# A change to a kernel

A Trainium2 kernel in raw Bass. Each change is traced through the code before it is run; then its result is given, and at the end why.

## The inputs

From the reference program:

~~~python
kernel_name = 'mk_gnn_resnorm_d4_gnn_r32_5a6bf7'
~~~

The reference program's inputs, by name, type and shape:

~~~text
x: float32 [3125, 128]
src: int32 [100000]
dst: int32 [100000]
edge_attr_64: float32 [100000, 64]
edge_type_32: int32 [100000]
edge_type_500: int32 [100000]
L0_gnn_rel_embedding: float32 [500, 128]
L0_gnn_W_e1: float32 [128, 384]
L0_gnn_W_e2: float32 [1, 128]
L1_gnn_Wq: float32 [128, 128]
L1_gnn_bq: float32 [128]
L1_gnn_Wk: float32 [128, 128]
L1_gnn_bk: float32 [128]
L1_gnn_Wv: float32 [128, 128]
L1_gnn_bv: float32 [128]
L1_gnn_We: float32 [64, 128]
L1_gnn_Wskip: float32 [128, 128]
L1_gnn_bskip: float32 [128]
L1_gnn_g1: float32 [128]
L1_gnn_b1: float32 [128]
L1_gnn_g2: float32 [128]
L1_gnn_b2: float32 [128]
L1_gnn_Wf1: float32 [128, 512]
L1_gnn_bf1: float32 [512]
L1_gnn_Wf2: float32 [512, 128]
L1_gnn_bf2: float32 [128]
L2_gnn_W_r: float32 [32, 128, 128]
L2_gnn_Wq_w: float32 [128, 128]
L2_gnn_Wq_b: float32 [128]
L2_gnn_Wk_w: float32 [384, 128]
L2_gnn_Wk_b: float32 [128]
L2_gnn_rule_emb: float32 [100, 128]
L2_gnn_bias: float32 [128]
L2_gnn_ln_gamma: float32 [128]
L2_gnn_ln_beta: float32 [128]
L2_gnn_rule_ids: int32 [4]
L3_gnn_W1_l: float32 [128, 128]
L3_gnn_W1_r: float32 [128, 128]
L3_gnn_att1: float32 [4, 32]
L3_gnn_b1: float32 [128]
L3_gnn_W2_l: float32 [128, 128]
L3_gnn_W2_r: float32 [128, 128]
L3_gnn_att2: float32 [4, 32]
L3_gnn_b2: float32 [128]
~~~

## The kernel

This version passes the check below. Parts that the changes do not touch are left out, as marked.

~~~python
import concourse.bass as bass
from concourse import mybir
from contextlib import ExitStack, contextmanager
F32, BF16 = mybir.dt.float32, mybir.dt.bfloat16
I32, U32, U16, U8 = mybir.dt.int32, mybir.dt.uint32, mybir.dt.uint16, mybir.dt.uint8
ALU = mybir.AluOpType
ACT = mybir.ActivationFunctionType
AX = mybir.AxisListType
ENG = mybir.EngineType
P = 128
N, E, D = 3125, 100000, 128
NT = (N + P - 1) // P
NPAD = NT * P
NLAST = N - (NT - 1) * P
RELS, TYPES = 500, 32
ED = 64
ROWS = 125
ECOL = E // ROWS
PAIR = 2 * P
U = 4
C = 16
HD = 8
G = 2 * -(-((E + (PAIR - 1) * NT) // PAIR) // C)
SEQ = G * P
# ... lines 25 to 39 left out
LQ = 164
class Count:
    def __init__(self, sem):
        self.sem, self.n = sem, 0
    def inc(self, ins, k=1):
        ins.then_inc(self.sem, k)
        self.n += k
    def wait(self, eng):
        eng.wait_ge(self.sem, self.n)
    def link(self, eng, ins):
        self.inc(ins)
        self.wait(eng)
# ... lines 52 to 56 left out
    def inc(self, ins):
        ins.then_inc(self.count.sem, 1)
        self.k += 1
    def wait(self, eng):
        eng.wait_ge(self.count.sem, self.i * self.per + (self.count.n + self.k))
    def link(self, eng, ins):
        self.inc(ins)
        self.wait(eng)
# ... lines 65 to 69 left out
def bc(ap, axis, n):
    u = ap.unsqueeze(axis)
    shape = list(u.shape)
    shape[axis] = n
    return u.to_broadcast(shape)
def gnn_kernel(nc, A, out):
    ctx = ExitStack()
    with ctx:
        nc_dram = lambda name, shape, dt=F32: nc.dram_tensor("scr_" + name, shape, dt, kind="Internal")
        def sb(name, shape, dt=F32):
            return ctx.enter_context(nc.sbuf_tensor("sb_" + name, shape, dt))
# ... lines 81 to 85 left out
        class Phase:
# ... lines 87 to 90 left out
            def __call__(self, name):
                self.counts.append(Count(self.stack.enter_context(nc.semaphore(name))))
# ... lines 93 to 99 left out
                    def _(sp):
                        for c in self.counts:
                            sp.sem_clear(c.sem)
# ... lines 103 to 106 left out
        d_msg = nc_dram("tab_msg", [NPAD * TYPES, 2 * D])
# ... lines 108 to 110 left out
        X = sb("x", [P, NT, D])
        ACC = sb("acc", [P, NT, W0])
        QT = sb("qt", [P, NT * LQ])
        ident = sb("ident", [P, P])
# ... lines 115 to 117 left out
        ones = sb("ones", [P, P])
# ... lines 119 to 135 left out
        FW = sb("fw", [P, SEQ])
        TT = sb("tt", [P, SEQ])
        KEPT = sb("kept", [P, 4 * G * C])
        signs = sb("signs", [P, 7])
        flips = sb("flips", [P, 7])
        PS = ctx.enter_context(nc.psum_tensor("psum", [P, 8, 512], F32))
        def over(buf, at, shape, dt=F32, parts=P):
# ... lines 143 to 156 left out
        at = Marks()
# ... lines 158 to 202 left out
        LAF = LA[:, :, :, :].rearrange("p g c h -> p (g c h)")
# ... lines 204 to 243 left out
                def _(sp):
                    for t, name in ((dst, "dst"), (kind, "edge_type_32"), (src, "src"), (rel, "edge_type_500")):
                        s_l.inc(sp.dma_start(t, A[name].rearrange("(p c) -> p c", p=ROWS)), 16)
# ... lines 247 to 303 left out
                def _(pe):
                    pe.wait_ge(s_v.sem, at.counted)
                    add_counts(pe, s_pe, NT)
# ... lines 307 to 311 left out
                def _(pool):
                    s_p.inc(pool.iota(ENDS, [[2 * P, BOTH]], base=2 * P - 1 - NILS, channel_multiplier=0,
                                      allow_small_or_imprecise_dtypes=True))
# ... lines 315 to 325 left out
                def _(pe):
                    pe.wait_ge(s_v.sem, 2)
                    add_counts(pe, s_pe, BOTH)
# ... lines 329 to 405 left out
                def _(pool):
                    fetch_attrs(pool, attrs)
                @block.sync
                def _(sp):
                    store_attrs(sp, stores)
# ... lines 411 to 423 left out
                def _(pool):
                    s_p.inc(pool.iota(tile_no, [[1, 8]], base=0, channel_multiplier=8, allow_small_or_imprecise_dtypes=True))
                    fetch_attrs(pool, attrs)
# ... lines 427 to 454 left out
                def _(sp):
                    store_attrs(sp, stores)
                @block.scalar
                def _(act):
                    for h in range(2):
                        act.wait_ge(s_pe.sem, h + 3)
                        s_c.inc(act.activation(to[:, 0, h * 4:(h + 1) * 4, :],
                                               PS[:, 6 + h, 0:4 * Q].rearrange("p (b q) -> p b q", b=4), ACT.Copy))
# ... lines 463 to 542 left out
        def turn(tag, src, dst, wide, attrs=(0, 0), stores=(0, 0)):
# ... lines 544 to 546 left out
            s_here = [sem(f"{tag}_here{h}") for h in range(2)]
# ... lines 548 to 569 left out
                def _(pool):
                    fetch_attrs(pool, attrs)
                @block.sync
                def _(sp):
                    store_attrs(sp, stores)
# ... lines 575 to 597 left out
        both = lambda place, h: place[:, h * P:(h + 1) * P]
# ... lines 599 to 617 left out
                def _(dve):
                    s_v.link(dve, dve.tensor_scalar(keyi, KEYI.rearrange("p c g -> p g c"), 6, None, ALU.logical_shift_right))
                    s_v.inc(dve.tensor_copy(REP.rearrange("p (g c h) -> p g c h", c=C, h=HD), bc(keyi, 3, HD)))
                @block.gpsimd
                def _(pool):
                    fetch_attrs(pool, attrs)
                @block.sync
                def _(sp):
                    store_attrs(sp, stores)
        def repeated_kinds(tag, attrs, stores):
# ... lines 628 to 630 left out
            H = HD // 2
# ... lines 632 to 647 left out
                def _(pool):
                    fetch_attrs(pool, attrs)
                @block.sync
                def _(sp):
                    store_attrs(sp, stores)
        def flags(tag, kinds, attrs, stores):
# ... lines 654 to 656 left out
            up, down = (up4, down4) if kinds else (up8, down8)
# ... lines 658 to 661 left out
                def _(pe):
                    pe.matmul(PS[:, 2, 0:1], up[:, :], keys_of[:, n - 1:n], start=True, stop=True)
                    pe.matmul(PS[:, 2, 1:2], down[:, :], keys_of[:, 0:1], start=True, stop=True).then_inc(s_pe.sem, 1)
# ... lines 665 to 687 left out
                def _(pool):
                    fetch_attrs(pool, attrs)
                @block.sync
                def _(sp):
                    store_attrs(sp, stores)
# ... lines 693 to 698 left out
                def _(dve):
                    for index, w in ((src_i, 1), (prj_i, 3)):
                        s_v.inc(dve.tensor_copy(gc(index), LIST.rearrange("p c g w -> p w g c")[:, w]))
                @block.sync
                def _(sp):
                    store_attrs(sp, stores)
                    attr_kept_all(sp)
        WCAT = over(TT, 0, [512])
        BIAS = over(TT, 512, [512], F32, 1)
# ... lines 708 to 710 left out
        HID = over(LAF, 0, [NT, D])
        def project(tag, src, width, keep, adds, sends, bias=True, attrs=(0, 0), room=0, own=None):
            sem = Phase()
            s_t, s_pe, s_a, s_v = sem(tag + "_t"), sem(tag + "_pe"), sem(tag + "_a"), sem(tag + "_v")
            s_st = [sem(f"{tag}_st{j}") for j in range(5)]
            s_here, s_stored = sem(tag + "_here"), sem(tag + "_stored")
            turns, whole = NT // 5, 16 * len(sends)
            qt = QT[:, 0:NT * (keep + room)].rearrange("p (t q) -> p t q", q=keep + room)[:, :, 0:keep]
            with sem.block() as block:
# ... lines 720 to 736 left out
                def _(pool):
                    fetch_attrs(pool, attrs)
# ... lines 739 to 765 left out
                def _(sp):
                    base = sends[0][0]
                    with sp.Fori(0, turns) as i:
                        for j in range(5):
                            sp.wait_ge(s_v.sem, i * 5 + j + 6)
                            for a, b, table in sends:
                                if table is d_msg:
                                    to = table[:, :].rearrange("(t p r) o -> t p r o", p=P, r=TYPES)[bass.ds(i * 5 + j, 1), :, :, D:2 * D]
# ... lines 774 to 781 left out
        class Norms:
# ... lines 783 to 785 left out
            def norm(self, dve, x, scratch, gamma=None, beta=None):
                v, mean, var = self.s_v, self.mean, self.var
# ... lines 788 to 800 left out
            def roots(self, act):
                for n in self.asked:
                    act.wait_ge(self.s_v.sem, n)
                    act.activation(self.var, self.var, ACT.Sqrt).then_inc(self.s_a.sem, 1)
        row_of = lambda name: A[name].rearrange("(a n) -> a n", a=1)
        rows_of = lambda name: row_of(name).to_broadcast([P, D])
# ... lines 807 to 832 left out
        def tiles_of(eng, which, table, at, n=C, top=NT - 1):
# ... lines 834 to 837 left out
        def scores(tag, kind, table, width, qw):
# ... lines 839 to 843 left out
            s_spill, s_stored = [sem(f"{tag}_spill{k}") for k in range(T)], sem(tag + "_stored")
            s_oh, s_ohT, s_ohc, s_q = (sem(tag + x) for x in ("_oh", "_ohT", "_ohc", "_q"))
            s_v, s_at, s_atc, s_e = sem(tag + "_v"), sem(tag + "_at"), sem(tag + "_atc"), sem(tag + "_e")
            qt = QT[:, 0:NT * qw].rearrange("p (t q) -> p t q", q=qw)
# ... lines 848 to 851 left out
            def turned(b):
                return PS[:, b, 0:U * P // 2].bitcast(BF16).rearrange("p (a d) -> p a d", d=P)
# ... lines 854 to 1038 left out
        def softmax(tag, flag, whole, H, divide, scale=1.0, own=False):
            sem = Phase()
            s_v, s_pe, s_a = sem(tag + "_v"), sem(tag + "_pe"), sem(tag + "_a")
            stages = []
# ... lines 1043 to 1113 left out
                def _(act):
                    act.wait_ge(s_v.sem, at.shifted)
                    act.activation(XS, XS, ACT.Exp, scale=-scale if own else scale).then_inc(s_a.sem, 1)
# ... lines 1117 to 1121 left out
        def aggregate(tag, heads, add, eps=0.0):
# ... lines 1123 to 1134 left out
            M = G // 2
# ... lines 1136 to 1139 left out
            def ready(m, k, e):
                return m * per + (start + (k - 1) * (2 + U) + 1 + e)
            with sem.block() as block:
                @block.vector
                def _(dve):
# ... lines 1145 to 1187 left out
                    to = ACC[:, :, 0:D]
# ... lines 1189 to 1207 left out
                def _(pe):
                    pe.sem_inc(s_sum.sem, T)
                    with pe.Fori(0, M) as m:
                        for k in range(T):
                            pe.wait_ge(s_v.sem, ready(m, k, 1))
# ... lines 1213 to 1219 left out
                def _(act):
                    with act.Fori(0, M) as m:
                        for k in range(T):
                            act.wait_ge(s_sum.sem, m * T + (k - 1 + T))
                            for e in range(2):
# ... lines 1225 to 1229 left out
                                act.activation(hot(nth), places(OHBS, k)[:, e, :, :], ACT.Copy).then_inc(s_oh.sem, 1)
# ... lines 1231 to 1235 left out
                def _(sp):
# ... lines 1237 to 1242 left out
                    with sp.Fori(0, M - 1) as m:
                        for k in range(T):
                            sp.wait_ge(s_v.sem, ready(m, k, 1))
                            sp.sem_inc(s_gate.sem, 1)
                            sp.wait_ge(s_oh.sem, m * (2 * T) + (2 * k + 2))
                            sp.sem_inc(s_gate.sem, 1)
                            load(m + 1, k)
        QT0 = QT[:, 0:NT * (D + 1)].rearrange("p (t q) -> p t q", q=D + 1)
        RELS = over(FW, 5200, [4, W0], F32, ROWS)
        ALPHAS = over(TT, 2400, [NT, P])
        def layer0_tables(attrs, more):
# ... lines 1254 to 1259 left out
            sem = Phase()
            s_l, s_v, s_pe = sem("l0w_l"), sem("l0w_v"), sem("l0w_pe")
            with sem.block() as block:
                @block.sync
                def _(sp):
                    s_l.inc(sp.dma_start(W1, A["L0_gnn_W_e1"].rearrange("d (a f) -> d a f", a=3)), 16)
                    s_l.inc(sp.dma_start(w2, A["L0_gnn_W_e2"].rearrange("a d -> d a")), 16)
                    s_l.inc(sp.dma_start(REL, A["L0_gnn_rel_embedding"].rearrange("(t p) d -> p t d", p=ROWS)), 16)
                @block.gpsimd
                def _(pool):
                    fetch_attrs(pool, attrs)
# ... lines 1271 to 1284 left out
                def _(dve):
                    s_v.inc(dve.memset(BIAS, 0.0))
                    s_v.inc(dve.memset(WCAT, 0.0))
                    s_v.wait(dve)
# ... lines 1289 to 1300 left out
        def source_rows(attrs, stores):
            each = over(XT, 0, [NT, P])
            flat = lambda t: t.rearrange("p t n -> p (t n)")
            sem = Phase()
            s_v, s_pe, s_a = sem("l0r_v"), sem("l0r_pe"), sem("l0r_a")
# ... lines 1306 to 1308 left out
                def _(dve):
                    s_v.inc(dve.tensor_tensor(each, bc(ident[:, :], 1, NT), bc(QT0[:, :, D], 2, P), ALU.mult))
                @block.tensor
                def _(pe):
                    pe.wait_ge(s_v.sem, 1)
                    for b in range(-(-whole // 512)):
                        a, z = b * 512, min(whole, b * 512 + 512)
                        s_pe.inc(pe.matmul(PS[:, b, 0:z - a], ones[:, :], flat(each)[:, a:z], start=True, stop=True))
                @block.gpsimd
                def _(pool):
                    fetch_attrs(pool, attrs)
                @block.sync
                def _(sp):
                    store_attrs(sp, stores)
                @block.scalar
                def _(act):
                    for b in range(-(-whole // 512)):
                        a, z = b * 512, min(whole, b * 512 + 512)
                        act.wait_ge(s_pe.sem, b + 1)
                        s_a.inc(act.activation(flat(ALPHAS)[:, a:z], PS[:, b, 0:z - a], ACT.Copy))
        def layer0_edges(tag):
# ... lines 1330 to 1336 left out
            sem = Phase()
            s_done, s_v, s_oh, s_t, s_tc, s_rel, s_hot, s_sum = (sem(tag + x) for x in
# ... lines 1339 to 1347 left out
            turned = lambda k: PS[:, 4 + k % 2, 0:256].bitcast(BF16)
            with sem.block() as block:
                @block.gpsimd
                def _(pool):
                    def rows(i):
                        for k in range(T):
                            pool.wait_ge(s_done.sem, i * T + k + 1)
                            pool.sem_inc(s_gate.sem, 1)
                            gather(pool, I1[:, k, :], d_dst[:, :], RA[:, k, :, :], s_land[k])
                    pool.sem_inc(attr_kept[SLOTS].sem, 16)
                    with pool.Fori(0, HOSTED) as i:
# ... lines 1359 to 1363 left out
                        pool.sem_inc(attr_gate.sem, 1)
# ... lines 1365 to 1368 left out
                def _(sp):
                    with sp.Fori(0, HOSTED) as i:
                        sp.wait_ge(attr_here[SLOTS].sem, i * (16 * U) + 16 * U)
                        sp.dma_start(d_attr[bass.ds(i, 1), :, C - U:C, :].rearrange("g p c d -> (g p) c d"),
                                     ATTRS[:, SLOTS, :, :]).then_inc(attr_kept[SLOTS].sem, 16)
                @block.vector
                def _(dve):
                    def rel_one_hots(k, at):
                        one_hot(dve, ONE[:, k, :, :], rdl, at).then_inc(s_oh.sem, 1)
                    def add(t, tiles):
                        for j in range(U):
                            acc = ACC[:, bass.ds(tiles[j], 1), :]
                            t.link(dve, dve.tensor_tensor(acc, acc, sums[:, j:j + 1, 0:W0], ALU.add))
# ... lines 1382 to 1388 left out
                    dve.sem_inc(s_v.sem, per)
# ... lines 1390 to 1414 left out
                def _(pe):
                    def turn_one_hots(k):
                        for j in range(U):
                            m = pe.transpose(turned(k)[:, j * P:(j + 1) * P], ONE[:, k, j, :], ident16[:, :])
                        m.then_inc(s_t.sem, 1)
# ... lines 1420 to 1432 left out
                    pe.wait_ge(s_tc.sem, 1)
# ... lines 1434 to 1436 left out
                    with pe.Fori(0, EG) as i:
                        parts = tiles_of(pe, ENG.PE, rbt, i * C + U, C, 3)
                        for k in range(T):
                            pe.wait_ge(s_oh.sem, i * T + k + 3)
                            turn_one_hots((k + 2) % T)
                            pe.wait_ge(s_tc.sem, i * T + k + 2)
# ... lines 1443 to 1448 left out
                def _(act):
                    def copy_one_hots(k):
                        act.activation(ONET[:, k, :, :].rearrange("p a d -> p (a d)"), turned(k), ACT.Copy)\
                           .then_inc(s_tc.sem, 1)
# ... lines 1453 to 1456 left out
                    for k in range(2):
                        act.wait_ge(s_t.sem, k + 1)
                        copy_one_hots(k)
                    s_made.inc(distances(0, 0))
                    with act.Fori(0, EG) as i:
                        t = Step(s_made, i, T * made)
                        for k in range(T):
# ... lines 1464 to 1467 left out
                            for j in range(U):
                                ins = act.activation(HOT[:, k, j, :], HOT[:, k, j, :], ACT.Relu, scale=less[:, j:j + 1],
                                                     bias=weight[:, j:j + 1])
                            ins.then_inc(s_hot.sem, 1)
                            act.wait_ge(s_t.sem, i * T + k + 3)
# ... lines 1473 to 1477 left out
        def layer0_nodes(attrs, stores):
            sem = Phase()
            s_v, s_a = sem("l0f_v"), sem("l0f_a")
            norms = Norms(s_v, s_a)
            S, Z = over(TT, 4200, [NT]), over(TT, 4232, [NT])
            own = over(FW, 0, [NT, D])
            with sem.block() as block:
                @block.vector
                def _(dve):
# ... lines 1487 to 1490 left out
                    v.wait(dve)
# ... lines 1492 to 1494 left out
                    v.link(dve, dve.tensor_tensor(own, own, bc(Z, 2, D), ALU.mult))
                    v.link(dve, dve.tensor_tensor(X[:, :, :], X[:, :, :], own, ALU.add))
                    norms.norm(dve, X[:, :, :], own)
                @block.gpsimd
                def _(pool):
                    fetch_attrs(pool, attrs)
                @block.sync
                def _(sp):
                    store_attrs(sp, stores)
                @block.scalar
                def _(act):
                    norms.roots(act)
        def layer1_tables(attrs):
            sem = Phase()
            s_l, s_v = sem("l1w_l"), sem("l1w_v")
            names = ("q", "k", "v", "skip")
            with sem.block() as block:
                @block.sync
                def _(sp):
                    for n, w in enumerate(names):
                        s_l.inc(sp.dma_start(WCAT[:, n * D:(n + 1) * D], A["L1_gnn_W" + w][:, :]), 16)
                        s_l.inc(sp.dma_start(BIAS[:, n * D:(n + 1) * D], row_of("L1_gnn_b" + w)), 16)
                    s_l.wait(sp)
                @block.vector
                def _(dve):
                    dve.wait_ge(s_l.sem, 128)
                    s_v.inc(dve.tensor_scalar(WCAT[:, 0:D], WCAT[:, 0:D], 0.25, None, ALU.mult))
                    s_v.inc(dve.tensor_scalar(BIAS[:, 0:D], BIAS[:, 0:D], 0.25, None, ALU.mult))
            project("l1p", X, 4 * D, D, (3 * D, 4 * D), [(D, 3 * D, d_kv)], attrs=attrs)
        def layer1():
            sem = Phase()
            s_l = sem("l1e_l")
            with sem.block() as block:
                @block.sync
                def _(sp):
                    s_l.inc(sp.dma_start(WE, A["L1_gnn_We"][:, :]), 16)
                    s_l.wait(sp)
            scores("l1s", "mha", d_kv, 2 * D, D)
            turn("l1ta", from_columns(LAF, True), to_columns(XT, True), True)
# ... lines 1534 to 1632 stand in the diff
            WQ = over(FW, 256, [D])
            WQT = over(FW, 384, [D])
            KM = over(FW, 512, [TYPES + 4])
            HREL = over(FW, 576, [TYPES])
            HRUL = over(FW, 640, [4])
            BQ = over(FW, 656, [1])
# ... lines 1639 to 1658 stand in the diff
                    pool.indirect_dma_start(out=RULE, out_offset=None, in_=A["L2_gnn_rule_emb"][:, :],
                                            in_offset=bass.IndirectOffsetOnAxis(ap=RID, axis=0)).then_inc(s_r.sem, 16)
                    s_r.n += 16
                    s_r.wait(pool)
# ... lines 1663 to 1771 stand in the diff
            turn("l2tb", from_columns(XT, False), to_halves, False)
            ROW2 = over(FW, 3200, [3, D])
            sem = Phase()
            s_l, s_v = sem("l2m_l"), sem("l2m_v")
            with sem.block() as block:
                @block.vector
                def _(dve):
                    al = ALPHA.rearrange("p (g c) -> p g c", c=C)
                    s_v.link(dve, dve.tensor_reduce(al, LA4, AX.X, ALU.add))
                    s_v.inc(dve.tensor_scalar(al, al, 0.25, None, ALU.mult))
            aggregate("l2g", 0, False)
            sem = Phase()
            s_l, s_v, s_a = sem("l2f_l"), sem("l2f_v"), sem("l2f_a")
            norms = Norms(s_v, s_a)
            H = ACC[:, :, 0:D]
            with sem.block() as block:
                @block.sync
                def _(sp):
                    for n, w in enumerate(("bias", "ln_gamma", "ln_beta")):
                        s_l.inc(sp.dma_start(ROW2[:, n, :], rows_of("L2_gnn_" + w)), 16)
                @block.vector
                def _(dve):
                    dve.wait_ge(s_l.sem, 48)
                    s_v.link(dve, dve.tensor_tensor(H, H, bc(ROW2[:, 0, :], 1, NT), ALU.add))
                    norms.norm(dve, H, over(FW, 0, [NT, D]), ROW2[:, 1, :], ROW2[:, 2, :])
                    s_v.link(dve, dve.tensor_scalar(H, H, 0.0, None, ALU.max))
                    s_v.link(dve, dve.tensor_tensor(X[:, :, :], X[:, :, :], H, ALU.add))
                    norms.norm(dve, X[:, :, :], over(FW, 0, [NT, D]))
                @block.scalar
                def _(act):
                    norms.roots(act)
        def gatv2(n, src, final):
            tag = f"l3{n}"
            sem = Phase()
            s_l = sem(tag + "w_l")
            with sem.block() as block:
                @block.sync
                def _(sp):
                    s_l.inc(sp.dma_start(WCAT[:, 0:D], A[f"L3_gnn_W{n}_r"][:, :]), 16)
# ... lines 1811 to 1813 left out
                    s_l.wait(sp)
            project(tag + "p", src, 2 * D, D, None, [(D, 2 * D, d_xl)], bias=False, room=4, own=(D, 2 * D))
            sem = Phase()
            s_v = sem(tag + "o_v")
            qt = QT[:, 0:NT * (D + 4)].rearrange("p (t q) -> p t q", q=D + 4)
# ... lines 1819 to 1832 left out
            sem = Phase()
            s_l, s_v, s_a = sem(tag + "f_l"), sem(tag + "f_v"), sem(tag + "f_a")
            norms = Norms(s_v, s_a)
            H = ACC[:, :, 0:D]
            with sem.block() as block:
                @block.sync
                def _(sp):
                    s_l.inc(sp.dma_start(ROW1, rows_of(f"L3_gnn_b{n}")), 16)
                    s_l.wait(sp)
                    if final:
# ... lines 1843 to 1845 left out
                        s_l.wait(sp)
# ... lines 1847 to 1859 left out
                def _(act):
                    norms.roots(act)
# ... lines 1862 to 1899 left out
~~~

## The check

Each version is built for the chip and then run in the instruction-level simulator with its race detector on. The run must end, and the outputs must be finite and agree with the reference within bounds. A version can fail by a data race, a semaphore race, a deadlock, NaN or inf, wrong values, a read of memory that it has not written, or a refusal by the build. The simulator fills memory that was never written with NaN and refuses most reads of bytes that still belong to an earlier tile.

## Change 1, to the kernel above

~~~diff
--- before.py
+++ after.py
@@ -1534,99 +1534,6 @@
             softmax("l1x", cD, whole_d, HD, False)
             turn("l1tb", from_columns(XT, True), to_columns(LAF, True), True)
             aggregate("l1g", HD, True)
-            RWS = over(FW, 3200, [4, D])
-            WF1 = over(FW, 3712, [4 * D])
-            WF2 = over(FW, 4224, [4, D])
-            BF1 = over(FW, 4736, [4])
-            BF2 = over(TT, 4300, [D], F32, 1)
-            H = ACC[:, :, 0:D]
-            sem = Phase()
-            s_l, s_v, s_a = sem("l1f_l"), sem("l1f_v"), sem("l1f_a")
-            norms = Norms(s_v, s_a)
-            with sem.block() as block:
-                @block.sync
-                def _(sp):
-                    for n, w in enumerate(("g1", "b1", "g2", "b2")):
-                        s_l.inc(sp.dma_start(RWS[:, n, :], rows_of("L1_gnn_" + w)), 16)
-                    s_l.inc(sp.dma_start(WF1, A["L1_gnn_Wf1"][:, :]), 16)
-                    s_l.inc(sp.dma_start(WF2, A["L1_gnn_Wf2"].rearrange("(c p) d -> p c d", p=P)), 16)
-                    s_l.inc(sp.dma_start(BF1, A["L1_gnn_bf1"].rearrange("(c p) -> p c", p=P),
-                                         allow_slow_non_contiguous=True), 16)
-                    s_l.inc(sp.dma_start(BF2, row_of("L1_gnn_bf2")), 16)
-                    s_l.wait(sp)
-                @block.vector
-                def _(dve):
-                    dve.wait_ge(s_l.sem, 128)
-                    norms.norm(dve, H, over(FW, 0, [NT, D]), RWS[:, 0, :], RWS[:, 1, :])
-                @block.scalar
-                def _(act):
-                    norms.roots(act)
-            hin, hT = over(TT, 0, [5, P]), over(TT, 640, [5, P])
-            gT = over(TT, 1280, [5, 4, P])
-            sem = Phase()
-            s_t, s_tc, s_up, s_g, s_dn, s_add = (sem("ffn" + x) for x in ("_t", "_tc", "_up", "_g", "_dn", "_add"))
-            s_here = sem("ffn_here")
-            with sem.block() as block:
-                @block.gpsimd
-                def _(pool):
-                    pool.sem_inc(s_t.sem, 1)
-                    with pool.Fori(0, NT // 5) as i:
-                        pool.wait_ge(s_t.sem, i * 5 + 1)
-                        pool.tensor_copy(hin, H[:, bass.ds(i * 5, 5), :]).then_inc(s_here.sem, 1)
-                @block.tensor
-                def _(pe):
-                    def up(i, j):
-                        pe.transpose(PS[:, 0, 0:P], hin[:, j, :], ident[:, :]).then_inc(s_t.sem, 1)
-                        pe.wait_ge(s_tc.sem, i * 5 + j + 1)
-                        for c in range(4):
-                            m = pe.matmul(PS[:, 1 + j, c * P:(c + 1) * P], WF1[:, c * P:(c + 1) * P], hT[:, j, :],
-                                          start=True, stop=True)
-                        m.then_inc(s_up.sem, 1)
-                    pe.sem_inc(s_add.sem, 1)
-                    with pe.Fori(0, NT // 5) as i:
-                        pe.wait_ge(s_here.sem, i + 1)
-                        up(i, 0)
-                        for j in range(5):
-                            if j < 4:
-                                up(i, j + 1)
-                            pe.wait_ge(s_g.sem, (i * 5 + j) * 4 + 4)
-                            pe.wait_ge(s_add.sem, i * 5 + j + 1)
-                            for c in range(4):
-                                pe.matmul(PS[:, 6, 0:D], gT[:, j, c, :], WF2[:, c, :], start=c == 0, stop=False)
-                            pe.matmul(PS[:, 6, 0:D], ones[0:1, :], BF2, start=False, stop=True).then_inc(s_dn.sem, 1)
-                @block.scalar
-                def _(act):
-                    with act.Fori(0, NT // 5) as i:
-                        for j in range(5):
-                            act.wait_ge(s_up.sem, i * 5 + j + 1)
-                            for c in range(4):
-                                act.activation(gT[:, j, c, :], PS[:, 1 + j, c * P:(c + 1) * P], ACT.Gelu, bias=BF1[:, c:c + 1])\
-                                   .then_inc(s_g.sem, 1)
-                @block.vector
-                def _(dve):
-                    def turned(i, j):
-                        dve.wait_ge(s_t.sem, i * 5 + j + 2)
-                        dve.tensor_copy(hT[:, j, :], PS[:, 0, 0:P]).then_inc(s_tc.sem, 1)
-                    with dve.Fori(0, NT // 5) as i:
-                        turned(i, 0)
-                        for j in range(5):
-                            if j < 4:
-                                turned(i, j + 1)
-                            dve.wait_ge(s_dn.sem, i * 5 + j + 1)
-                            at = bass.ds(i * 5 + j, 1)
-                            dve.tensor_tensor(HID[:, at, :], H[:, at, :], PS[:, 6:7, 0:D], ALU.add).then_inc(s_add.sem, 1)
-            sem = Phase()
-            s_v, s_a = sem("l1n_v"), sem("l1n_a")
-            norms = Norms(s_v, s_a)
-            with sem.block() as block:
-                @block.vector
-                def _(dve):
-                    norms.norm(dve, HID, over(FW, 0, [NT, D]), RWS[:, 2, :], RWS[:, 3, :])
-                    s_v.link(dve, dve.tensor_tensor(X[:, :, :], X[:, :, :], HID, ALU.add))
-                    norms.norm(dve, X[:, :, :], over(FW, 0, [NT, D]))
-                @block.scalar
-                def _(act):
-                    norms.roots(act)
         def layer2():
             WR = over(XT, 0, [TYPES, D])
             WK2, WK3 = over(FW, 0, [D]), over(FW, 128, [D])
@@ -1639,20 +1546,58 @@
             RID = over(FW, 660, [1], U32, 4)
             RULE = over(FW, 700, [D], F32, 4)
             M = TYPES + 4
-            sem = Phase()
-            s_l, s_v, s_pe, s_id = sem("l2w_l"), sem("l2w_v"), sem("l2w_pe"), sem("l2w_id")
+            RWS = over(KEPT, 0, [4, D])
+            WF1 = over(KEPT, 512, [4 * D])
+            WF2 = over(KEPT, 1024, [4, D])
+            BF1 = over(KEPT, 1536, [4])
+            BF2 = over(KEPT, 1600, [D], F32, 1)
+            H = ACC[:, :, 0:D]
+            FIRST = 3
+            scratch = over(TT, 1024, [FIRST, D])
+            xT, hT = over(TT, 1408, [P]), over(TT, 1536, [P])
+            gT = over(TT, 1664, [4, P])
+            mean, var = over(TT, 2200, [FIRST]), over(TT, 2204, [FIRST])
+            stages = [over(FW, 1024, [4, 512]), over(FW, 1024 + 2048, [4, 512])]
+            KEY = over(FW, 5500, [D])
+            qt = QT[:, 0:NT * LQ].rearrange("p (t q) -> p t q", q=LQ)
+            WRF = WR.rearrange("p r o -> p (r o)")
+            target = d_msg[:, :].rearrange("(t p r) o -> t p r o", p=P, r=TYPES)
+            sem = Phase()
+            s_l, s_w, s_id, s_v, s_a = sem("l2w_l"), sem("l2w_w"), sem("l2w_id"), sem("l2w_v"), sem("l2w_a")
             s_r, = sem.rows_moved(1)
-            with sem.block() as block:
-                @block.sync
-                def _(sp):
+            s_t, s_xt, s_up, s_g, s_dn, s_add = (sem("ffn" + x) for x in ("_t", "_xt", "_up", "_g", "_dn", "_add"))
+            s_prep, s_prepc = sem("l2w_prep"), sem("l2w_prepc")
+            s_pe, s_c, s_key = sem("pr_pe"), [sem(f"pr_c{h}") for h in range(2)], sem("pr_key")
+            s_st, s_kept, s_sent = [sem(f"pr_st{h}") for h in range(2)], sem("pr_kept"), sem("pr_sent")
+            ready, entered, rooted, roots = {}, {}, {}, []
+            turned, moved_in = {}, {}
+            def bank(n):
+                return PS[:, n % 2 + 2 * (n // 2 % 2), :]
+            with sem.block() as block:
+                @block.sync
+                def _(sp):
+                    for n, w in enumerate(("g1", "b1", "g2", "b2")):
+                        s_l.inc(sp.dma_start(RWS[:, n, :], rows_of("L1_gnn_" + w)), 16)
+                    s_l.inc(sp.dma_start(WF1, A["L1_gnn_Wf1"][:, :]), 16)
+                    s_l.inc(sp.dma_start(WF2, A["L1_gnn_Wf2"].rearrange("(c p) d -> p c d", p=P)), 16)
+                    s_l.inc(sp.dma_start(BF1, A["L1_gnn_bf1"].rearrange("(c p) -> p c", p=P),
+                                         allow_slow_non_contiguous=True), 16)
+                    s_l.inc(sp.dma_start(BF2, row_of("L1_gnn_bf2")), 16)
                     s_id.inc(sp.dma_start(RID.bitcast(I32), A["L2_gnn_rule_ids"].rearrange("(p a) -> p a", a=1)), 16)
                     wk = A["L2_gnn_Wk_w"].rearrange("(a f) d -> a f d", a=3)
                     for t, src in ((WR, A["L2_gnn_W_r"].rearrange("r f o -> f r o")), (WQ, A["L2_gnn_Wq_w"][:, :]),
                                    (WCAT[:, 0:D], A["L2_gnn_Wq_w"][:, :]), (WCAT[:, LQ:LQ + D], wk[0]), (WK2, wk[1]), (WK3, wk[2]),
                                    (BIAS[:, 0:D], row_of("L2_gnn_Wq_b")), (BIAS[:, LQ:LQ + D], row_of("L2_gnn_Wk_b")),
                                    (BQ, A["L2_gnn_Wq_b"].rearrange("(p a) -> p a", a=1))):
-                        s_l.inc(sp.dma_start(t, src), 16)
-                    s_l.wait(sp)
+                        s_w.inc(sp.dma_start(t, src), 16)
+                    for i in range(NT):
+                        for m in range(2):
+                            for h in range(2):
+                                sp.wait_ge(s_c[h].sem, i * 4 + 2 * m + 2)
+                            sp.dma_start(target[i, :, m * 16:(m + 1) * 16, 0:D],
+                                         stages[m].rearrange("p a (r o) -> p (a r) o", o=D)).then_inc(s_st[m].sem, 16)
+                    for s in (s_st[0], s_st[1], s_sent):
+                        sp.wait_ge(s.sem, NT * 16)
                 @block.gpsimd
                 def _(pool):
                     pool.wait_ge(s_id.sem, 16)
@@ -1663,109 +1608,198 @@
                 @block.vector
                 def _(dve):
                     v = s_v
-                    dve.wait_ge(s_l.sem, 9 * 16)
-                    v.link(dve, dve.tensor_reduce(HREL, WR, AX.X, ALU.add))
-                    v.link(dve, dve.tensor_scalar(HREL, HREL, 1.0 / D, None, ALU.mult))
-                    dve.wait_ge(s_pe.sem, 1)
-                    v.inc(dve.tensor_copy(HRUL, PS[:, 0, 0:4]))
-                    v.inc(dve.tensor_copy(WQT, PS[:, 1, 0:D]))
-                    dve.wait_ge(s_pe.sem, 2)
-                    v.inc(dve.tensor_copy(KM[:, 0:TYPES], PS[:, 2, 0:TYPES]))
-                    v.inc(dve.tensor_copy(KM[:, TYPES:M], PS[:, 2, TYPES:M]))
-                    dve.wait_ge(s_pe.sem, 3)
-                    v.inc(dve.tensor_copy(WCAT[:, D:LQ], PS[:, 3, 0:M]))
-                    v.inc(dve.tensor_copy(BIAS[:, D:LQ], PS[0:1, 4, 0:M]))
+                    def norm(x, name, gamma=None, beta=None):
+                        n = x.shape[1]
+                        mu, va = mean[:, 0:n], var[:, 0:n]
+                        v.link(dve, dve.tensor_reduce(mu, x, AX.X, ALU.add))
+                        v.link(dve, dve.tensor_scalar(mu, mu, 1.0 / D, None, ALU.mult))
+                        v.link(dve, dve.tensor_tensor(x, x, bc(mu, 2, D), ALU.subtract))
+                        v.link(dve, dve.tensor_tensor(scratch[:, 0:n, :], x, x, ALU.mult))
+                        v.link(dve, dve.tensor_reduce(va, scratch[:, 0:n, :], AX.X, ALU.add))
+                        v.link(dve, dve.tensor_scalar(va, va, 1.0 / D, 1e-5, ALU.mult, ALU.add))
+                        roots.append(name)
+                        rooted[name] = (v.n, va)
+                        dve.wait_ge(s_a.sem, len(roots))
+                        v.link(dve, dve.reciprocal(va, va))
+                        v.link(dve, dve.tensor_tensor(x, x, bc(va, 2, D), ALU.mult))
+                        if gamma is not None:
+                            v.link(dve, dve.tensor_tensor(x, x, bc(gamma, 1, n), ALU.mult))
+                            v.link(dve, dve.tensor_tensor(x, x, bc(beta, 1, n), ALU.add))
+                    def enter(a, b):
+                        norm(H[:, a:b, :], ("in", a), RWS[:, 0, :], RWS[:, 1, :])
+                        for f in range(a, b):
+                            entered[f] = v.n
+                    def leave(a, b):
+                        dve.wait_ge(s_add.sem, b)
+                        hid, x = HID[:, a:b, :], X[:, a:b, :]
+                        norm(hid, ("hid", a), RWS[:, 2, :], RWS[:, 3, :])
+                        v.link(dve, dve.tensor_tensor(x, x, hid, ALU.add))
+                        norm(x, ("out", a))
+                        for f in range(a, b):
+                            ready[f] = v.n
+                    def add(f):
+                        dve.wait_ge(s_dn.sem, f + 1)
+                        dve.tensor_tensor(HID[:, f, :], H[:, f, :], PS[:, 7, 0:D], ALU.add).then_inc(s_add.sem, 1)
+                    def copy(i, n):
+                        if i:
+                            dve.wait_ge(s_st[n // 4].sem, i * 16)
+                        dve.wait_ge(s_pe.sem, i * 8 + n + 1)
+                        dve.tensor_copy(stages[n // 4][:, n % 4, :], bank(n)).then_inc(s_c[0].sem, 1)
+                    def keys(i):
+                        dve.wait_ge(s_key.sem, i + 1)
+                        dve.tensor_copy(qt[:, i, :], PS[:, 5, 0:LQ])
+                        if i:
+                            dve.wait_ge(s_sent.sem, i * 16)
+                        dve.tensor_copy(KEY, PS[:, 5, LQ:LQ + D]).then_inc(s_kept.sem, 1)
+                    dve.wait_ge(s_l.sem, 8 * 16)
+                    enter(0, FIRST)
+                    dve.wait_ge(s_w.sem, 9 * 16)
+                    s_prepc.link(dve, dve.tensor_reduce(HREL, WR, AX.X, ALU.add))
+                    s_prepc.inc(dve.tensor_scalar(HREL, HREL, 1.0 / D, None, ALU.mult))
+                    dve.wait_ge(s_prep.sem, 1)
+                    s_prepc.inc(dve.tensor_copy(HRUL, PS[:, 0, 0:4]))
+                    s_prepc.inc(dve.tensor_copy(WQT, PS[:, 1, 0:D]))
+                    enter(FIRST, FIRST + 2)
+                    dve.wait_ge(s_prep.sem, 2)
+                    s_prepc.inc(dve.tensor_copy(KM[:, 0:TYPES], PS[:, 2, 0:TYPES]))
+                    s_prepc.inc(dve.tensor_copy(KM[:, TYPES:M], PS[:, 2, TYPES:M]))
+                    dve.wait_ge(s_prep.sem, 3)
+                    s_prepc.inc(dve.tensor_copy(WCAT[:, D:LQ], PS[:, 3, 0:M]))
+                    s_prepc.inc(dve.tensor_copy(BIAS[:, D:LQ], PS[0:1, 5, 0:M]))
+                    for f in range(FIRST):
+                        add(f)
+                    leave(0, FIRST)
+                    for i in range(NT):
+                        for n in (0, 2, 4):
+                            copy(i, n)
+                        keys(i)
+                        copy(i, 6)
+                        if i + FIRST < NT:
+                            add(i + FIRST)
+                        if i % 2 and i + 2 < NT:
+                            leave(i + 2, i + 4)
+                        if i % 2 == 0 and i + 5 < NT:
+                            enter(i + 5, i + 7)
                 @block.tensor
                 def _(pe):
-                    pe.wait_ge(s_l.sem, 9 * 16)
+                    def turn(what, source):
+                        pe.transpose(PS[:, 4, (what[0] == "h") * P:(what[0] == "h") * P + P], source, ident[:, :])\
+                          .then_inc(s_t.sem, 1)
+                        s_t.n += 1
+                        turned[what] = s_t.n
+                    def turn_h(f):
+                        pe.wait_ge(s_v.sem, entered[f])
+                        turn(("h", f), H[:, f, :])
+                    def up(f):
+                        pe.wait_ge(s_xt.sem, turned["h", f])
+                        for c in range(4):
+                            m = pe.matmul(PS[:, 6, c * P:(c + 1) * P], WF1[:, c * P:(c + 1) * P], hT, start=True, stop=True)
+                        m.then_inc(s_up.sem, 1)
+                    def down(f):
+                        pe.wait_ge(s_g.sem, f * 4 + 4)
+                        if f:
+                            pe.wait_ge(s_add.sem, f)
+                        for c in range(4):
+                            pe.matmul(PS[:, 7, 0:D], gT[:, c, :], WF2[:, c, :], start=c == 0, stop=False)
+                        pe.matmul(PS[:, 7, 0:D], ones[0:1, :], BF2, start=False, stop=True).then_inc(s_dn.sem, 1)
+                    def product(i, n):
+                        q = i * 4 + n // 2
+                        if q >= 2:
+                            pe.wait_ge(s_c[n % 2].sem, q - 1)
+                        pe.matmul(bank(n), xT, WRF[:, n * 512:(n + 1) * 512], start=True, stop=True).then_inc(s_pe.sem, 1)
+                    def keys(i):
+                        if i:
+                            pe.wait_ge(s_kept.sem, i)
+                        pe.matmul(PS[:, 5, 0:LQ + D], xT, WCAT[:, 0:LQ + D], start=True, stop=False)
+                        pe.matmul(PS[:, 5, 0:LQ + D], ones[0:1, :], BIAS[:, 0:LQ + D], start=False, stop=True)\
+                          .then_inc(s_key.sem, 1)
+                    turn_h(0)
+                    pe.wait_ge(s_w.sem, 9 * 16)
                     s_r.wait(pe)
                     pe.transpose(PS[:, 0, 0:4], RULE, ident[0:4, 0:4])
-                    pe.transpose(PS[:, 1, 0:D], WQ, ident[:, :]).then_inc(s_pe.sem, 1)
-                    pe.wait_ge(s_v.sem, 4)
+                    pe.transpose(PS[:, 1, 0:D], WQ, ident[:, :]).then_inc(s_prep.sem, 1)
+                    up(0)
+                    pe.wait_ge(s_prepc.sem, 4)
                     pe.matmul(PS[:, 2, 0:TYPES], WK2, HREL, start=True, stop=True)
-                    pe.matmul(PS[:, 2, TYPES:M], WK3, HRUL, start=True, stop=True).then_inc(s_pe.sem, 1)
-                    pe.wait_ge(s_v.sem, 6)
+                    pe.matmul(PS[:, 2, TYPES:M], WK3, HRUL, start=True, stop=True).then_inc(s_prep.sem, 1)
+                    down(0)
+                    turn_h(1)
+                    up(1)
+                    pe.wait_ge(s_prepc.sem, 6)
                     pe.matmul(PS[:, 3, 0:M], WQT, KM, start=True, stop=True)
-                    pe.matmul(PS[0:1, 4, 0:M], BQ, KM, start=True, stop=True).then_inc(s_pe.sem, 1)
-            stages = [over(FW, 1024, [4, 512]), over(FW, 1024 + 2048, [4, 512])]
-            xT = over(FW, 5200, [P])
-            sem = Phase()
-            s_here, s_stored = sem("pr_here"), sem("pr_stored")
-            xin = over(FW, 5330, [1, P])
-            s_t, s_tc, s_pe, s_c = sem("pr_t"), sem("pr_tc"), sem("pr_pe"), [sem(f"pr_c{h}") for h in range(2)]
-            s_st, s_key, s_kept, s_sent = [sem(f"pr_st{h}") for h in range(2)], sem("pr_key"), sem("pr_kept"), sem("pr_sent")
-            KEY = over(FW, 5500, [2, D])
-            qt = QT[:, 0:NT * LQ].rearrange("p (t q) -> p t q", q=LQ)
-            WRF = WR.rearrange("p r o -> p (r o)")
-            target = d_msg[:, :].rearrange("(t p r) o -> t p r o", p=P, r=TYPES)
-            with sem.block() as block:
-                @block.gpsimd
-                def _(pool):
-                    with pool.Fori(0, NT) as i:
-                        pool.wait_ge(s_t.sem, i + 1)
-                        pool.tensor_copy(xin, X[:, bass.ds(i, 1), :]).then_inc(s_here.sem, 1)
-                @block.tensor
-                def _(pe):
-                    pe.sem_inc(s_t.sem, 1)
-                    with pe.Fori(0, NT) as i:
-                        pe.wait_ge(s_here.sem, i + 1)
-                        pe.transpose(PS[:, 4, 0:P], xin.rearrange("p a d -> p (a d)"), ident[:, :]).then_inc(s_t.sem, 1)
-                        pe.wait_ge(s_tc.sem, i + 1)
-                        for n in range(8):
-                            pe.wait_ge(s_c[n % 2].sem, i * 4 + n // 2 + 1)
-                            pe.matmul(PS[:, n % 2 + 2 * (n // 2 % 2), :], xT, WRF[:, n * 512:(n + 1) * 512],
-                                      start=True, stop=True).then_inc(s_pe.sem, 1)
-                            if n == 3:
-                                pe.wait_ge(s_kept.sem, i + 1)
-                                pe.matmul(PS[:, 5, 0:LQ + D], xT, WCAT[:, 0:LQ + D], start=True, stop=False)
-                                pe.matmul(PS[:, 5, 0:LQ + D], ones[0:1, :], BIAS[:, 0:LQ + D], start=False, stop=True)\
-                                  .then_inc(s_key.sem, 1)
-                def copies(eng, copy, h):
-                    eng.sem_inc(s_c[h].sem, 2)
-                    with eng.Fori(0, NT) as i:
-                        if h == 1:
-                            eng.wait_ge(s_t.sem, i + 2)
-                            copy(xT, PS[:, 4, 0:P]).then_inc(s_tc.sem, 1)
-                        for n in range(h, 8, 2):
-                            m = n // 4
-                            eng.wait_ge(s_stored.sem, i * 2 + m + 1)
-                            eng.wait_ge(s_pe.sem, i * 8 + n + 1)
-                            copy(stages[m][:, n % 4, :], PS[:, n % 2 + 2 * (n // 2 % 2), :]).then_inc(s_c[h].sem, 1)
-                        if h == 0:
-                            eng.wait_ge(s_key.sem, i + 1)
-                            copy(qt[:, bass.ds(i, 1), :], PS[:, 5:6, 0:LQ])
-                            eng.wait_ge(s_sent.sem, i * 16 + 16)
-                            copy(KEY[:, 0, :], PS[:, 5, LQ:LQ + D]).then_inc(s_kept.sem, 1)
-                        else:
-                            eng.wait_ge(s_kept.sem, i + 2)
-                            eng.dma_start(target[bass.ds(i, 1), :, :, D:2 * D].rearrange("t p r o -> (t p) r o"),
-                                          bc(KEY[:, 0, :], 1, TYPES)).then_inc(s_sent.sem, 16)
-                @block.vector
-                def _(dve):
-                    dve.sem_inc(s_kept.sem, 1)
-                    copies(dve, dve.tensor_copy, 0)
+                    pe.matmul(PS[0:1, 5, 0:M], BQ, KM, start=True, stop=True).then_inc(s_prep.sem, 1)
+                    down(1)
+                    for f in range(2, FIRST):
+                        turn_h(f)
+                        up(f)
+                        down(f)
+                    pe.wait_ge(s_prepc.sem, 8)
+                    for i in range(NT):
+                        f = i + FIRST
+                        pe.wait_ge(s_v.sem, ready[i])
+                        turn(("x", i), X[:, i, :])
+                        if f < NT:
+                            turn_h(f)
+                        pe.wait_ge(s_xt.sem, turned["x", i])
+                        product(i, 0)
+                        product(i, 1)
+                        if f < NT:
+                            up(f)
+                        product(i, 2)
+                        product(i, 3)
+                        keys(i)
+                        product(i, 4)
+                        product(i, 5)
+                        if f < NT:
+                            down(f)
+                        product(i, 6)
+                        product(i, 7)
                 @block.scalar
                 def _(act):
-                    copies(act, lambda o, i: act.activation(o, i, ACT.Copy), 1)
-                @block.sync
-                def _(sp):
-                    def send(i, m):
-                        for h in range(2):
-                            sp.wait_ge(s_c[h].sem, i * 4 + (2 * m + 4))
-                        sp.dma_start(target[bass.ds(i, 1), :, m * 16:(m + 1) * 16, 0:D].rearrange("t p r o -> (t p) r o"),
-                                     stages[m].rearrange("p a (r o) -> p (a r) o", o=D)).then_inc(s_st[m].sem, 16)
-                    sp.sem_inc(s_stored.sem, 1)
-                    sp.sem_inc(s_st[1].sem, 16)
-                    sp.sem_inc(s_sent.sem, 16)
-                    with sp.Fori(0, NT) as i:
-                        send(i, 0)
-                        sp.wait_ge(s_st[1].sem, i * 16 + 16)
-                        sp.sem_inc(s_stored.sem, 1)
-                        send(i, 1)
-                        sp.wait_ge(s_st[0].sem, i * 16 + 16)
-                        sp.sem_inc(s_stored.sem, 1)
-                    sp.wait_ge(s_st[1].sem, NT * 16 + 16)
-                    sp.wait_ge(s_sent.sem, NT * 16 + 16)
+                    def root(name):
+                        n, va = rooted[name]
+                        act.wait_ge(s_v.sem, n)
+                        act.activation(va, va, ACT.Sqrt).then_inc(s_a.sem, 1)
+                    def column(what, to):
+                        act.wait_ge(s_t.sem, turned[what])
+                        at = (what[0] == "h") * P
+                        act.activation(to, PS[:, 4, at:at + P], ACT.Copy).then_inc(s_xt.sem, 1)
+                    def gelu(f):
+                        act.wait_ge(s_up.sem, f + 1)
+                        for c in range(4):
+                            act.activation(gT[:, c, :], PS[:, 6, c * P:(c + 1) * P], ACT.Gelu, bias=BF1[:, c:c + 1])\
+                               .then_inc(s_g.sem, 1)
+                    def copy(i, n):
+                        if i:
+                            act.wait_ge(s_st[n // 4].sem, i * 16)
+                        act.wait_ge(s_pe.sem, i * 8 + n + 1)
+                        act.activation(stages[n // 4][:, n % 4, :], bank(n), ACT.Copy).then_inc(s_c[1].sem, 1)
+                    act.wait_ge(s_l.sem, 8 * 16)
+                    root(("in", 0))
+                    for f in range(FIRST):
+                        column(("h", f), hT)
+                        gelu(f)
+                        if f == 0:
+                            root(("in", FIRST))
+                    root(("hid", 0))
+                    root(("out", 0))
+                    for i in range(NT):
+                        column(("x", i), xT)
+                        if i + FIRST < NT:
+                            column(("h", i + FIRST), hT)
+                        copy(i, 1)
+                        copy(i, 3)
+                        if i + FIRST < NT:
+                            gelu(i + FIRST)
+                        copy(i, 5)
+                        act.wait_ge(s_kept.sem, i + 1)
+                        act.dma_start(target[i, :, :, D:2 * D], bc(KEY, 1, TYPES)).then_inc(s_sent.sem, 16)
+                        copy(i, 7)
+                        if i % 2 and i + 2 < NT:
+                            root(("hid", i + 2))
+                            root(("out", i + 2))
+                        if i % 2 == 0 and i + 5 < NT:
+                            root(("in", i + 5))
             scores("l2s", "rules", d_msg, 2 * D, LQ)
             turn("l2ta", from_halves, to_columns(XT, False), False)
             softmax("l2x", cK4, whole_k, HD // 2, True, float(D) ** -0.5)
~~~

### Trace

1. Inventory, in diff order.
 - The layer-1 FFN phases go (`l1f`, `ffn`, `l1n`).
 - `layer2` gains RWS, WF1, WF2, BF1 and BF2 over KEPT 0..1728, and scratch, xT, hT, gT, mean and var over TT 1024..2207. It keeps stages over FW 1024..5120 and KEY over FW 5500.
 - SP loads `s_l` (8 DMAs) and `s_w` (9 DMAs), then stores with a static loop.
 - DVE runs `enter`, `leave`, `add`, `copy` and `keys`. PE runs `turn`, `up`, `down`, `product` and `keys`. ACT runs `root`, `column`, `gelu`, `copy` and the key DMA.
 - Banks: 0-3 products, 4 both transposes, 5 keys, 6 up, 7 down.

2. Space. G is 2*ceil(416/16) = 52, so KEPT has 4*52*16 = 3328 columns and 1728 fit. FW and TT have 6656 columns. In TT: WCAT 0..512, BIAS 512..1024, scratch 1024..1408, xT to 1536, hT to 1664, gT to 2176, mean 2200..2203, var 2204..2207. All are disjoint. In FW: the weights and RULE end at 828, stages run 1024..5120, KEY runs 5500..5628. No overlap. Whether KEPT still holds live data is decided in lines left out.

3. Node coverage, NT = 25. `enter` covers 0-2, 3-4, then i=0 gives 5-6 and i=18 gives 23-24. `leave` covers 0-2, then i=1 gives 3-4 and i=21 gives 23-24. `add(i + FIRST)` ends at i=21 with 24. At i=1 `leave(3, 5)` waits `s_add` for 5, and add(4) has just run. Each tile is normalised once before use.

4. Do the square roots match? DVE asks in0, in3, hid0, out0, in5, hid3, out3. ACT runs root in0, root in3 after gelu(0), hid0, out0, then in5 at i=0 and hid3, out3 at i=1. The order is equal, and `len(roots)` is the right count each time. The dicts are filled by DVE before PE and ACT read them in the trace.

5. Start-up cycle? PE: turn_h(0), `s_w`, `s_r`, two transposes (`s_prep` 1), up(0), wait `s_prepc` 4. DVE reaches 4 before enter(3,5): HREL twice, HRUL, WQT. enter(3,5) needs root in3, which needs gelu(0), which needs up(0), issued before the wait. `s_prepc` 6 follows `s_prep` 2, and 8 follows `s_prep` 3. down(1) waits `s_add` 1, which DVE gives after 8, and `s_prep` 3 precedes down(1). No cycle.

6. Steady loop. Product q = 4i + n//2 waits `s_c` at q-1, the copy of product q-2 out of the same bank. At i=0, n=4: q=2 waits 1. At i=24, n=6: q=99 waits 98. ACT takes copies 1 and 3, gelu(f), copy 5, the key DMA, copy 7. PE supplies 1, up(f), 3, keys, 5, then down(f) after gelu. DVE takes 0, 2, 4, keys, 6. Every wait is met by an earlier issue.

7. Stores. SP waits both `s_c` for 4i+2 on half 0 and 4i+4 on half 1. The writers of a half wait `s_st` for 16i, so each stage is free and only one DMA per semaphore is in flight. KEY is rewritten after `s_sent` reaches 16i. The Trainium skill's DMA page says the full 16 means that all data landed, and these waits use full multiples. The final waits are 400 on each. The key and message columns 0:D and D:2D are disjoint. This closes.

8. Operand reuse. hT for f+1 is written after turn_h(f+1), which PE issues after up(f). gT for f+1 follows up(f+1), after down(f). The Trainium skill's TensorE page says that matmuls complete in program order, so both close. xT is rewritten only after the next x transpose. Bank 6 is refilled after down(f) has waited all four gelus of f. Bank 7 is protected by `s_add` at f, bank 5 by `s_kept` at i and `s_prepc` 8 at first. WF1 is reached through `s_v`, behind DVE's wait for `s_l` 128.

9. Bank 4: is every PE write ordered against every ACT read? `turn` writes column 0 for x and column P for h, both in bank 4, 128 fp32 columns each. In the loop PE issues `turn(("x", i), ...)`, whose increment lets ACT run `column(("x", i), xT)`, a read of PS[:, 4, 0:128]. PE goes straight on to `turn_h(f)`, whose only wait is `s_v` at entered[f]. At i=0, f=3, enter(3,5) has long ended, so the wait is met. Between the two transposes nothing waits `s_xt`; that wait stands after both. With three start-up turns, the x turn raises `s_t` to 4, ACT starts on 4, and the h transpose writes 4's bank on all four quadrants while ACT reads.

10. Do disjoint columns help? The Trainium skill's PSUM page says that a TensorE write and a ScalarE read on one bank × quadrant collide even at disjoint columns, and that the guard must be by bank. In the removed code the x transpose had bank 4 alone and the FFN transpose had bank 0 alone, each with its copy awaited before the next transpose. Here the pair is unordered for i = 0 to 21, and ends at f = 25.

11. Other bank sharing. The start-up transposes of h0, h1, h2 are separated by `up`, which waits `s_xt`. The x transpose of i=1 follows up(3), which waited for the h copy. DVE reads of banks 0 and 1 precede products by `s_prepc` 8. Bank 5's two DVE reads end before `s_kept`. Only the x/h pair is exposed.

12. Weighing. Deadlock, counts, stores and coverage trace clean. The unordered pair on bank 4 recurs in 22 iterations and first arises at i=0, before any output is compared. The liveness of KEPT is a lesser doubt that the printed lines cannot settle. The remaining chance of a pass rests on the check judging PSUM by bytes, since the columns are disjoint. The forecast is a PSUM bank conflict between TensorE's h transpose and ScalarE's copy of x.

Verdict before the run: it fails with a data race (chance of passing: 40 in 100).

### Result

The version failed with a data race.

~~~text
PsumBankConflict: PSUM bank conflict (core 0): Activation READ(psum) and the earlier PE WRITE(psum) both use PSUM bank 4, partitions 0-31, and nothing orders them: the earlier instruction is PE instruction #7727 and engine Activation is only synchronized with PE instructions through #7726.
Prior Instruction I-13880 :  PE Matmult wait:S[l2w_v]>=20 out=[dt.float32@psum_set+2176:[[4096, 128], [1, 128]]] in=[dt.float32@sb_ident_set:[[128, 128], [1, 128]], dt.float32@sb_acc_set+390:[[3250, 128], [1, 128]]] start_tensor_calc=True stop_tensor_calc=True is_transpose=True tile_size=(128, 128) tile_position=(0, 0)  update:S[ffn_t]++1
Current Instruction I-14763 : ACT Activation wait:S[ffn_t]>=4 out=[dt.float32@sb_tt_set+1408:[[6656, 128], [1, 128]]] in=[dt.float32@psum_set+2048:[[4096, 128], [1, 128]], 0, 1, 0] func=ActivationFunctionType.Copy  update:S[ffn_xt]++1
~~~

## Trying a fix

Step 9 found it: PE #7727, waiting `l2w_v` >= 20, is `turn_h(3)` writing bank 4 at +2176. ACT's `column(("x", 0), xT)` reads +2048 after `ffn_t` >= 4, which covers only #7726. PE must wait for that copy's `s_xt` before `turn_h`.

~~~diff
--- before.py
+++ after.py
@@ -1739,7 +1739,7 @@
                         pe.wait_ge(s_v.sem, ready[i])
                         turn(("x", i), X[:, i, :])
+                        pe.wait_ge(s_xt.sem, turned["x", i])
                         if f < NT:
                             turn_h(f)
-                        pe.wait_ge(s_xt.sem, turned["x", i])
                         product(i, 0)
                         product(i, 1)
~~~

The h transpose now follows ACT's copy of x, and `up(f)` still waits for the h copy before the next x transpose, so bank 4 has one user at a time. Counts and the order on ACT stay as they were, and ACT's x copy needs only the x transpose, so no cycle arises. What remains is a fault hidden behind the first, chiefly live data in KEPT, which rests on lines left out. Chance of passing: 83 in 100.

The patched version passed the check.

The pass bears out the pair that step 9 named and shows that no second fault stops this check; the patched version was not run on a chip. The patch cures the fault, giving up only the overlap of `turn_h(f)` with ACT's x copy. The cause's "PE must wait" is too strong: ACT's x copy could also have waited for `turned["h", f]`.

## Why change 1 failed

The deciding rule is the message's and that of the PSUM page that step 10 cites: a TensorE write and a ScalarE read on one bank and quadrant must be ordered, even at disjoint columns. Before the change the two transposes ran in separate phases, and each awaited its copy through `s_tc`. By that page a chip is harmed: `PSUM_COLLISION` if the two overlap, and colliding reads mostly return wrong data.

The trace in hindsight. The forecast was right. Step 9 decided it, step 10 supplied the bank rule and step 11 isolated the pair. One number is false. Step 2 has "2*ceil(416/16)": the floor division (100000+6375)//256 is 415, and ceil(415/16) is still 26, so G=52 stands. Step 4's "The dicts are filled by DVE" is too wide: PE's `turn` fills `turned`, and it does so before ACT reads it. Step 7 lists its columns in reverse: KEY goes to D:2D and the stages go to 0:D, which are disjoint all the same. Step 12's doubt about judging PSUM by bytes is settled by the message. Step 2's open doubt on KEPT rested on left-out lines; the patched version keeps that layout and passes, so it does not fail this check. The patched version also keeps the counts and stores of steps 3 to 7.

To carry over. When a rewrite lets two engines use one PSUM bank, even in different columns, check that each access of one engine is ordered against every access of the other in the same bank and quadrant: for each pair, one of the two must wait for the other, in either order.
